# A change to a kernel

A Trainium2 kernel in Tile. Each change is traced through the code before it is run; then its result is given, and at the end why.

## The inputs

From the reference program:

~~~python
kernel_name = 'mk_decoder_preln_d2_seqx_r4_78df49'
~~~

The reference program's inputs, by name, type and shape:

~~~text
x: float32 [8, 256, 512]
ctx_2048: float32 [8, 256, 512]
mask_BxS2_ik0: int32 [8, 256]
L0_attn_w_qkv: float32 [1536, 512]
L0_attn_w_out: float32 [512, 512]
L0_attn_w_c1: float32 [128, 512]
L0_attn_w_c2: float32 [1, 128]
L0_xattn_Wq: float32 [512, 512]
L0_xattn_bq: float32 [512]
L0_xattn_Wk: float32 [512, 512]
L0_xattn_bk: float32 [512]
L0_xattn_Wv: float32 [512, 512]
L0_xattn_bv: float32 [512]
L0_xattn_Wo: float32 [512, 512]
L0_xattn_bo: float32 [512]
L0_xattn_ln_gamma: float32 [512]
L0_xattn_ln_beta: float32 [512]
L0_xattn_residual_scale: float32 []
L0_ffn_gate_weight: float32 [64, 512]
L0_ffn_Wg: float32 [64, 352, 512]
L0_ffn_Wu: float32 [64, 352, 512]
L0_ffn_Wd: float32 [64, 512, 352]
L0_ffn_Sg: float32 [704, 512]
L0_ffn_Su: float32 [704, 512]
L0_ffn_Sd: float32 [512, 704]
L1_attn_in_proj_w: float32 [1284, 512]
L1_attn_conv_w: float32 [768, 4]
L1_attn_conv_b: float32 [768]
L1_attn_dt_bias: float32 [4]
L1_attn_A_log: float32 [4]
L1_attn_D: float32 [4]
L1_attn_norm_w: float32 [512]
L1_attn_out_proj_w: float32 [512, 512]
L1_xattn_gamma: float32 []
L1_ffn_Wr: float32 [512, 8]
L1_ffn_br: float32 [8]
L1_ffn_W1: float32 [512, 2048]
L1_ffn_b1: float32 [2048]
L1_ffn_W2: float32 [2048, 512]
L1_ffn_b2: float32 [512]
L1_ffn_A1: float32 [8, 16, 512]
L1_ffn_B1: float32 [8, 2048, 16]
L1_ffn_A2: float32 [8, 16, 2048]
L1_ffn_B2: float32 [8, 512, 16]
~~~

## The kernel

This version passes the check below. Parts that the changes do not touch are left out, as marked.

~~~python
from contextlib import ExitStack
import numpy as np
import concourse.bass as bass
from concourse import mybir
F32 = mybir.dt.float32
I32 = mybir.dt.int32
U32 = mybir.dt.uint32
U8 = mybir.dt.uint8
BF16 = mybir.dt.bfloat16
AF = mybir.ActivationFunctionType
ALU = mybir.AluOpType
AX = mybir.AxisListType
PSUM = bass.MemoryType.PSUM
DRAM = bass.MemoryType.DRAM
P = 128
B, S, D = 8, 256, 512
T = B * S
NT = T // P
HC = D // P
LN_EPS = 1e-5
HD = 32
SCALE = HD**-0.5
NEG = -1e30
E0, M0, CAP, TOPK, NG, TG = 64, 352, 192, 6, 8, 3
MS, MB = 704, 118
EXPERT_BLOCKS = ((0, 128), (128, 112), (240, 112))
NSLOT = E0 * CAP
NSC = NSLOT // P
BAD = 16384
NH1, NST = 4, 128
E1, F1, R1 = 8, 2048, 16
LORA = 2.0
CONST_W = {
# ... lines 34 to 37 left out
NORM_W = {"sel": 56, "spread": HC * P}
COL_W = {"bq": 4, "bk": 4, "conv_b": 6, "conv_w": 24, "norm_w": 4, "b1": 16, "end": 1}
ROW_W = {
# ... lines 41 to 43 left out
SMALL_W = {"gate": HC * E0, "wr": HC * E1, "wdt": HC * NH1}
FFN_W = {"a1": HC * P, "b2l": D}
def offsets(widths):
    at, out = 0, {}
    for name, w in widths.items():
        out[name] = (at, at + w)
        at += w
    return out
class Decoder:
    def __init__(self, ctx, tc, a, out):
        self.tc, self.nc, self.a, self.out = tc, tc.nc, a, out
        self.cpool = ctx.enter_context(tc.tile_pool(name="const", bufs=1))
        self.xpool = ctx.enter_context(tc.tile_pool(name="x", bufs=1))
        self.wpool = ctx.enter_context(tc.tile_pool(name="w", bufs=8))
        self.dram = ctx.enter_context(tc.tile_pool(name="dram", bufs=1, space=DRAM))
    def pool(self, name, bufs=2):
        return self.tc.tile_pool(name=name, bufs=bufs, reuse_waits="tile")
    def psum(self, name):
        return self.tc.tile_pool(name=name, bufs=1, space=PSUM, reuse_waits="tile")
    def bank(self, tag):
        return self.ps.tile([P, 512], F32, tag=tag, name=tag, bufs=4 if tag == "sc" else 2)
    def weight(self, src, n, w, rows=P):
        t = self.wpool.tile([P, 2048], F32, tag="w", name="w")
        v = t[:rows, : n * w].rearrange("p (n w) -> p n w", n=n)
        self.nc.sync.dma_start(v, src)
        return v
    def pin(self, ins):
        return self.tc.keep_in_program_order(ins)
    def mm(self, out, lhs, rhs, start=True, stop=True):
        self.pin(self.nc.tensor.matmul(out, lhs, rhs, start=start, stop=stop))
    def load_constants(self):
        nc, a = self.nc, self.a
        c = self.cpool.tile([P, sum(CONST_W.values())], F32, name="c_const")
# ... lines 77 to 80 left out
        for i in range(NT):
            t = self.xpool.tile([P, D], F32, name=f"x{i}")
            nc.sync.dma_start(t, a["x"][i * P : (i + 1) * P, :])
            self.x.append(t)
        c = self.cpool.tile([P, sum(COL_W.values())], F32, name="c_cols")
        nc.sync.dma_start(c, a["cols"])
        self.col = {k: c[:, lo:hi] for k, (lo, hi) in offsets(COL_W).items()}
        c = self.cpool.tile([P, sum(ROW_W.values())], F32, name="c_rows")
        nc.sync.dma_start(c, a["rows"].partition_broadcast(P))
        self.row = {k: c[:, lo:hi] for k, (lo, hi) in offsets(ROW_W).items()}
        c = self.cpool.tile([P, sum(SMALL_W.values())], F32, name="c_small")
        nc.sync.dma_start(c, a["small"])
        self.small = {k: c[:, lo:hi] for k, (lo, hi) in offsets(SMALL_W).items()}
        self.nhalf = self.cpool.tile([P, 16], F32, name="c_nhalf")
        nc.vector.memset(self.nhalf, -0.5)
    def stage_constants(self, pool, name, widths):
        c = pool.tile([P, sum(widths.values())], F32, name=name)
        self.nc.sync.dma_start(c, self.a[name])
        return {k: c[:, lo:hi] for k, (lo, hi) in offsets(widths).items()}
    def rsqrt(self, pool, v, eps, tag):
        nc = self.nc
        n = v.shape[1]
        e = pool.tile([P, n], F32, tag=tag + "e", name=tag + "e")
        nc.vector.tensor_scalar(e, v, eps, None, ALU.add)
        r = pool.tile([P, n], F32, tag=tag + "r", name=tag + "r")
        nc.gpsimd.tensor_tensor(r, e, self.nhalf[:, :n], ALU.pow)
        return r
    def layernorm(self, pool, src, dst=None):
        nc = self.nc
        st = pool.tile([P, 6], F32, tag="ln_st", name="ln_st")
        nc.vector.bn_stats(st, src)
        mv = pool.tile([P, 2], F32, tag="ln_mv", name="ln_mv")
        nc.vector.bn_aggr(mv, st)
        r = self.rsqrt(pool, mv[:, 1:2], LN_EPS, "ln")
        if dst is None:
            dst = pool.tile([P, D], F32, tag="xn", name="xn", bufs=3)
        nc.vector.tensor_scalar(dst, src, mv[:, 0:1], r, ALU.subtract, ALU.mult)
        return dst
    def transpose(self, src, dst, n=HC):
        nc = self.nc
        t = self.bank("pt")
        for c in range(n):
            nc.tensor.transpose(t[:, c * P : (c + 1) * P], src[:, c * P : (c + 1) * P], self.ident)
        nc.any.tensor_copy(dst, t[:, : n * P].rearrange("p (c t) -> p c t", c=n))
    def project(self, out, lhs, rhs, n=HC):
        for c in range(n):
            self.nc.tensor.matmul(out, lhs(c), rhs(c), start=c == 0, stop=c == n - 1)
    def nan_clean(self, pool, src, tag, late=False, bufs=2):
        nc = self.nc
        shape = list(src.shape)
        fin = pool.tile(shape, U8, tag="fin", name="fin")
        nc.vector.tensor_scalar(fin, src, 0.0, 0.0, ALU.mult, ALU.is_equal)
        pos = pool.tile(shape, F32, tag="pos", name="pos", bufs=1)
        nc.gpsimd.tensor_scalar(pos, src, 0.0, 1e4, ALU.max, ALU.min)
        got = pool.tile(shape, F32, tag=tag, name=tag, bufs=bufs)
        nc.vector.tensor_scalar(got, src, 0.0, -1e4, ALU.min, ALU.max)
        (nc.gpsimd if late else nc.vector).tensor_tensor(got, got, pos, ALU.add)
        nc.vector.copy_predicated(got, fin, src)
        return got
    def diag(self, pool, r, n, tag="dg"):
        d = pool.tile([P, n, P], F32, tag=tag, name=tag, bufs=3)
        self.nc.gpsimd.tensor_tensor(
            d,
            self.ident.unsqueeze(1).to_broadcast([P, n, P]),
            r.unsqueeze(2).to_broadcast([P, n, P]),
            ALU.mult,
        )
        return d
    def l0_attention(self):
        nc, a = self.nc, self.a
        LEAD = 10
        W = 3 * P // 2
# ... lines 153 to 157 left out
        head = lambda j: slice(j * HD, (j + 1) * HD)
        half = lambda h: slice(h * S, (h + 1) * S)
        pairs = [i ^ 1 for i in range(32)]
        with ExitStack() as ctx:
# ... lines 162 to 164 left out
            bank = lambda: ps.tile([P, D], F32, tag="mm", name="mm", bufs=2)
            identb = one.tile([P, P], BF16, name="identb")
            nc.vector.tensor_copy(identb, self.ident)
            minus = one.tile([P, HC, P], BF16, name="minus")
# ... lines 169 to 174 left out
            def product(terms):
                for n, (out, lhs, rhs) in enumerate(terms):
                    self.mm(out, lhs, rhs, start=n == 0, stop=n == len(terms) - 1)
            def open_mm(out, lhs, rhs, start, stop):
                self.pin(nc.tensor.matmul(out, lhs, rhs, start=start, stop=stop, skip_group_check=True))
            def normal(b):
                made[b]["xn"] = [self.layernorm(pool, self.x[2 * b + i]) for i in range(2)]
            def turn(b):
                xnT = pool.tile([P, HC, S], F32, tag="xnT", name="xnT")
                for i, xn in enumerate(made[b]["xn"]):
                    t = bank()
                    for c in range(HC):
                        blk = slice(c * P, (c + 1) * P)
                        self.pin(nc.tensor.transpose(t[:, blk], xn[:, blk], self.ident))
                    nc.scalar.copy(xnT[:, :, i * P : (i + 1) * P], t.rearrange("p (c t) -> p c t", c=HC))
                made[b]["xnT"] = xnT
            def features(b, name, o):
# ... lines 192 to 201 left out
                got = pool.tile([P, D], F32, tag=f"{name}{o}", name=f"{name}{o}", bufs=3)
                nc.scalar.copy(got, t)
                turned = pool.tile([P, D], F32, tag="turned", name="turned")
# ... lines 205 to 209 left out
            def values(b, i):
                t = bank()
                product([(t, made[b]["xnT"][:, c, i * P : (i + 1) * P], wv[:, c, :]) for c in range(HC)])
                v = made[b][f"v{i}"] = pool.tile([P, D], F32, tag=f"v{i}", name=f"v{i}", bufs=3)
                nc.scalar.copy(v, t)
            def step(n):
# ... lines 216 to 218 left out
                if b1 < B:
                    g, h = divmod(s1, 2)
                    q, k, o = made[b1][f"q{g // 2}"], made[b1][f"k{g // 2}"], g % 2 * S
                    sc = ps.tile([P, 2, D], F32, tag="s", name="s")
# ... lines 223 to 225 left out
                if 0 <= n and b2 < B:
# ... lines 227 to 229 left out
                    st = ps.tile([P, 2, D], F32, tag="st", name="st")
# ... lines 231 to 236 left out
                if b1 < B:
                    if s1 == 0:
                        made[b1]["m"] = pool.tile([P, 2, 4, HC], F32, tag="m", name="m", bufs=6)
                    g, h = divmod(s1, 2)
                    for j in (2 * h, 2 * h + 1):
                        for i, (lo, hi) in enumerate(((0, P), (P, P + W))):
                            seen = pool.tile([P, W], F32, tag="seen", name="seen")
# ... lines 244 to 249 left out
                if 0 <= n and b2 < B:
# ... lines 251 to 256 left out
                    if h == 1:
                        made[b2][g] = pool.tile([P, 4, W + P], F32, tag="e", name="e", bufs=3)
# ... lines 259 to 261 left out
            def split(b):
                parts = pool.tile([P, 2, P], BF16, tag="parts", name="parts")
# ... lines 264 to 266 left out
                for n in range(3):
                    at = cols[:, :, :, n : n + 3 * HC : 3]
                    nc.vector.tensor_copy(at, m)
                    if n < 2:
                        rest = pool.tile([P, 2, 4, HC], F32, tag="m", name="m", bufs=6)
# ... lines 272 to 274 left out
            def turn_maxima(b):
                t = ps.tile([P, 2 * D], BF16, tag="mm", name="mt", bufs=2)
                for i in range(2):
                    self.pin(nc.tensor.transpose(t[:, i * P : (i + 1) * P], made[b]["parts"][:, i, :], identb))
                mT = made[b]["mT"] = pool.tile([P, S], BF16, tag="mT", name="mT")
                nc.scalar.copy(mT, t[:, :S])
            def outputs(b, g, which):
                w = made[b]
                e = w[g]
                if which == "acc":
                    if g % 2 == 0:
                        w["acc"] = ps.tile([P, D], F32, tag="acc", name="acc")
                    first, o, lhs = g % 2 == 0, g % 2 * S, lambda i, j: w[f"v{i}"][:, (4 * g + j) * HD : (4 * g + j + 1) * HD]
                else:
                    if g == 0:
                        w["sums"] = ps.tile([P, S], F32, tag="sums", name="sums")
# ... lines 291 to 297 left out
                if which == "acc" and g % 2 == 1:
                    w[f"o{g // 2}"] = o = pool.tile([P, D], F32, tag=f"o{g // 2}", name=f"o{g // 2}")
                    nc.scalar.copy(o, w["acc"])
                if which == "sums" and g == 3:
                    w["r"] = r = pool.tile([P, S], F32, tag="r", name="r")
                    nc.vector.reciprocal(r, w["sums"])
            def divide(b, o):
                w = made[b]
                t = bank()
                for h in range(2):
                    g = 2 * o + h
                    self.mm(t[:, half(h)], spread[:, g * P : (g + 1) * P], w["r"])
                nc.vector.tensor_tensor(w[f"o{o}"], w[f"o{o}"], t, ALU.mult)
            def result(b, i):
                w = made[b]
                t = bank()
                product([
                    (t, w[f"o{c // 2}"][:, c % 2 * S + i * P : c % 2 * S + (i + 1) * P], wo[:, c, :])
                    for c in range(HC)
                ])
                x = self.x[2 * b + i]
                nc.vector.tensor_tensor(x, x, t, ALU.add)
# ... lines 320 to 329 left out
            for n in range(-16, 8 * B + 18):
                if n >= -LEAD:
                    step(n)
                for lag, which in ((2, "acc"), (3, "sums")):
                    p = n - lag
                    if p >= 0 and p < 8 * B and p % 2 == 1:
                        outputs(p // 8, p % 8 // 2, which)
                for d, work in between[n % 8]:
                    if 0 <= n // 8 + d < B:
                        work(n // 8 + d)
    def l0_cross(self, front):
# ... lines 341 to 344 left out
        LO, HI = float(np.exp(np.float32(-50.0))), float(np.exp(np.float32(50.0)))
        head = lambda j: slice(j * HD, (j + 1) * HD)
        half = lambda h: slice(h * S, (h + 1) * S)
        with ExitStack() as ctx:
            one = ctx.enter_context(self.pool("b0c", 1))
            pool = ctx.enter_context(self.pool("b0"))
            ps = ctx.enter_context(self.psum("b0p"))
            bank = lambda: ps.tile([P, D], F32, tag="mm", name="mm", bufs=2)
            res = one.tile([P, 1], F32, name="res")
            nc.vector.tensor_scalar(res, self.row["res"], 0.0, 0.3, ALU.max, ALU.min)
            mi = one.tile([P, 2 * B], I32, name="mi")
            nc.sync.dma_start(mi, a["maskT"])
            upper = one.tile([P, 2 * B], F32, name="upper")
            nc.vector.tensor_copy(upper, mi)
            nc.vector.tensor_scalar(upper, upper, 0.5, HI, ALU.is_gt, ALU.mult)
            nc.vector.tensor_scalar(upper, upper, LO, None, ALU.max)
            at = self.stage_constants(one, "norm", NORM_W)
            sel, spread = at["sel"], at["spread"]
            made = {b: {} for b in range(B)}
            moe = front(one, pool, bank)
            def product(terms):
                for n, (out, lhs, rhs) in enumerate(terms):
                    self.mm(out, lhs, rhs, start=n == 0, stop=n == len(terms) - 1)
            def context(b):
                made[b]["ct"] = []
                for c in range(HC // 2):
                    t = pool.tile([P, 2 * S], F32, tag="raw", name="raw")
                    nc.sync.dma_start(
                        t.rearrange("p (c t) -> p c t", c=2),
                        a["ctxT"][2 * c * P : 2 * (c + 1) * P, half(b)].rearrange("(c p) t -> p c t", p=P),
                    )
                    made[b]["ct"].append(self.nan_clean(pool, t, f"ct{c}", True, 1))
            def normal(b):
                made[b]["xn"] = [pool.tile([P, D], F32, tag="xn", name="xn", bufs=3) for _ in range(2)]
                for i, xn in enumerate(made[b]["xn"]):
                    self.layernorm(pool, self.x[2 * b + i], xn)
            def turn(b):
                xnT = pool.tile([P, HC, S], F32, tag="xnT", name="xnT", bufs=1)
                for i, xn in enumerate(made[b]["xn"]):
                    t = bank()
                    for c in range(HC):
                        blk = slice(c * P, (c + 1) * P)
                        self.pin(nc.tensor.transpose(t[:, blk], xn[:, blk], self.ident))
                    nc.scalar.copy(xnT[:, :, i * P : (i + 1) * P], t.rearrange("p (c t) -> p c t", c=HC))
                made[b]["xnT"] = xnT
            def features(b, name, o):
                w, bias = (wq, "bq") if name == "q" else (wk, "bk")
                t = bank()
                raw = pool.tile([P, 2 * S], F32, tag="raw", name="raw")
                for h in range(2):
                    n = 2 * o + h
                    if name == "q":
                        src = [made[b]["xnT"][:, c, :] for c in range(HC)]
                    else:
                        src = [made[b]["ct"][c // 2][:, half(c % 2)] for c in range(HC)]
                    product([(t[:, half(h)], w[:, c, n * P : (n + 1) * P], src[c]) for c in range(HC)])
                for h in range(2):
                    n = 2 * o + h
                    nc.scalar.activation(
                        raw[:, half(h)], t[:, half(h)], AF.Identity, bias=self.col[bias][:, n : n + 1]
                    )
                made[b][f"{name}{o}"] = self.nan_clean(pool, raw, f"{name}{o}", True)
            def values(b, i):
                t = bank()
                ct = made[b]["ct"]
                product([
                    (t, ct[c // 2][:, c % 2 * S + i * P : c % 2 * S + (i + 1) * P], wv[:, c, :])
                    for c in range(HC)
                ])
                raw = pool.tile([P, D], F32, tag="raw", name="raw")
                nc.vector.tensor_tensor(raw, t, self.row["bv"], ALU.add)
                made[b][f"v{i}"] = self.nan_clean(pool, raw, f"v{i}", True)
            def scores(b, s):
                g, kc = divmod(s, 2)
                w, o = made[b], g % 2 * S
                q, k = w[f"q{g // 2}"], w[f"k{g // 2}"]
                if kc == 0:
                    w["st"] = ps.tile([P, 4, 2, S], F32, tag="st", name="st")
                st = w["st"]
                for j in range(4):
                    self.mm(st[:, j, kc, :], k[head(j), o + kc * P : o + (kc + 1) * P], q[head(j), o : o + S])
                e = pool.tile([P, 4, S], F32, tag="e", name="e", bufs=3)
                nc.scalar.activation(e, st[:, :, kc, :], AF.Exp, scale=SCALE)
                low = pool.tile([P, 4, S], F32, tag="low", name="low", bufs=1)
                nc.vector.tensor_scalar(low, e, 1.0, LO, ALU.min, ALU.max)
                nc.vector.scalar_tensor_tensor(e, e, 1.0, low, ALU.max, ALU.mult)
                nc.vector.tensor_scalar(e, e, upper[:, 2 * b + kc : 2 * b + kc + 1], None, ALU.min)
                w[s] = e
            def outputs(b, s):
                g, kc = divmod(s, 2)
                w = made[b]
                e = w.pop(s)
                if s % 4 == 0:
                    w["acc"] = ps.tile([P, D], F32, tag="acc", name="acc")
                if s == 0:
                    w["sums"] = ps.tile([P, S], F32, tag="sums", name="sums")
                for j in range(4):
                    h = slice((4 * g + j) * HD, (4 * g + j + 1) * HD)
                    self.mm(w["acc"][head(j), half(g % 2)], w[f"v{kc}"][:, h], e[:, j, :], kc == 0, kc == 1)
                for j in range(4):
                    self.mm(w["sums"][head(j), :], sel[:, 24 - 8 * g : 56 - 8 * g], e[:, j, :], s == 0, s == 7)
                if s % 4 == 3:
                    w[f"o{g // 2}"] = o = pool.tile([P, D], F32, tag=f"o{g // 2}", name=f"o{g // 2}", bufs=2 - g // 2)
                    nc.scalar.copy(o, w["acc"])
                if s == 7:
                    w["r"] = r = pool.tile([P, S], F32, tag="r", name="r", bufs=1)
                    nc.scalar.copy(r, w["sums"])
                    nc.vector.scalar_tensor_tensor(r, r, 1e-8, r, ALU.mult, ALU.add)
                    nc.vector.reciprocal(r, r)
            def divide(b, o):
                w = made[b]
                t = bank()
                for h in range(2):
                    g = 2 * o + h
                    self.mm(t[:, half(h)], spread[:, g * P : (g + 1) * P], w["r"])
                nc.vector.tensor_tensor(w[f"o{o}"], w[f"o{o}"], t, ALU.mult)
            def result(b, i):
# ... lines 462 to 467 left out
                raw = pool.tile([P, D], F32, tag="raw", name="raw")
                nc.vector.tensor_tensor(raw, t, self.row["bo"], ALU.add)
                d = self.nan_clean(pool, raw, "d")
                mu = pool.tile([P, 1], F32, tag="mu", name="mu")
# ... lines 472 to 474 left out
                var = pool.tile([P, 1], F32, tag="var", name="var")
# ... lines 476 to 518 left out
    def l0_moe(self, outer):
        nc, a = self.nc, self.a
        xn_d = self.dram.tile([T, D], F32, name="xn_d")
        y_d = self.dram.tile([NSLOT, D], F32, name="y_d")
        keep = outer.enter_context(self.pool("c0k", 1))
        topw = keep.tile([P, NT, 8], F32, name="topw")
        read = keep.tile([P, TOPK, NT], I32, name="read")
        slots = keep.tile([P, NSC], I32, name="slots")
# ... lines 527 to 530 left out
        def combine(pool, b):
            for i in (2 * b, 2 * b + 1):
                for k in range(TOPK):
                    y = pool.tile([P, D], F32, tag="ye", name="ye", bufs=6)
                    nc.gpsimd.indirect_dma_start(
                        y, None, y_d, bass.IndirectOffsetOnAxis(ap=read[:, k, i : i + 1], axis=0)
                    )
                    nc.vector.scalar_tensor_tensor(
                        self.x[i], y, topw[:, i, k : k + 1], self.x[i], ALU.mult, ALU.add
                    )
        return combine
    def l0_front(self, one, pool, bank, xn_d, topw, read, slots):
# ... lines 543 to 546 left out
        for n, name in (("g", "Sg"), ("u", "Su")):
            for c in range(2):
                t = self.wpool.tile([P, 2048], F32, tag="w", name="w")
# ... lines 550 to 555 left out
        for m in range(4, n_m):
            sd.append(one.tile([P, D], F32, name=f"sd{m}")[: rows(m), :])
            nc.sync.dma_start(sd[m], a["Sd"][m * MB : m * MB + rows(m), :])
        maps = [self.dram.tile([NSLOT, 1], I32, name=f"map{k}_d") for k in range(2)]
        by_lane = lambda m: m.rearrange("(p i) o -> p (i o)", p=P)
        zero = one.tile([P, NSC], I32, name="zero")
# ... lines 562 to 564 left out
        tok = one.tile([P, NT], I32, name="tok")
        nc.gpsimd.iota(tok, [[P, NT]], base=0, channel_multiplier=1)
        token = one.tile([P, NT], F32, name="token")
        nc.vector.tensor_copy(token, tok)
        nc.vector.tensor_scalar(token, token, 1.0, None, ALU.add)
        cum = one.tile([P, E0], F32, name="cum")
        nc.vector.memset(cum, 0.0)
        late = one.tile([P, E0], F32, name="late")
        nc.vector.memset(late, 0.0)
        work = {}
        def normal(b):
            work[b] = {"xn": [self.layernorm(pool, self.x[2 * b + i]) for i in range(2)]}
            for i, xn in enumerate(work[b]["xn"]):
                nc.sync.dma_start(xn_d[(2 * b + i) * P : (2 * b + i + 1) * P, :], xn)
        def turn(b):
            xnT = work[b]["xnT"] = pool.tile([P, HC, S], F32, tag="mT", name="mT", bufs=1)
            for i, xn in enumerate(work[b]["xn"]):
                t = bank()
                for c in range(HC):
                    blk = slice(c * P, (c + 1) * P)
                    self.pin(nc.tensor.transpose(t[:, blk], xn[:, blk], self.ident))
                nc.scalar.copy(xnT[:, :, i * P : (i + 1) * P], t.rearrange("p (c t) -> p c t", c=HC))
        def route(b):
            w = work[b]
            gate = self.small["gate"].rearrange("p (c e) -> p c e", c=HC)
            t = bank()
            lo = t[:, : 2 * E0].rearrange("p (i e) -> p i e", i=2)
            for i in range(2):
                for c in range(HC):
                    self.mm(lo[:, i, :], w["xnT"][:, c, i * P : (i + 1) * P], gate[:, c, :], c == 0, c == HC - 1)
            w["topi"] = topi = pool.tile([P, 2, 8], F32, tag="topi", name="topi")
            w["sel"] = self.l0_choose(pool, lo, topw[:, 2 * b : 2 * b + 2, :], topi)
        def slot(b):
            w = work[b]
            t = bank()
            pos = pool.tile([P, 2, E0], F32, tag="pos_e", name="pos_e", bufs=1)
# ... lines 601 to 608 left out
            past = pool.tile([P, 2, E0], F32, tag="past", name="past", bufs=1)
# ... lines 610 to 615 left out
            hit = pool.tile([P, 4, S], F32, tag="low", name="hit", bufs=1)
# ... lines 617 to 622 left out
            both = pool.tile([P, 2, TOPK], F32, tag="both", name="both")
            nc.vector.tensor_reduce(both, hit, AX.X, ALU.add)
            code = pool.tile([P, 2, TOPK], I32, tag="code", name="code")
# ... lines 626 to 636 left out
        def lanes(code, shape, tag, n=P):
            new = lambda name: pool.tile(shape, I32, tag=tag + name, name=tag + name)[:n]
            lane, col, write, far = (new(name) for name in ("lane", "col", "write", "far"))
            nc.vector.tensor_scalar(lane, code, P - 1, None, ALU.bitwise_and)
            nc.vector.tensor_scalar(col, code, 7, P - 1, ALU.logical_shift_right, ALU.bitwise_and)
            nc.vector.scalar_tensor_tensor(write, lane, float(NSC), col, ALU.mult, ALU.add)
            nc.vector.tensor_scalar(far, code, BAD, None, ALU.bitwise_and)
            nc.vector.tensor_tensor(write, write, far, ALU.add)
            return write
        def last():
# ... lines 647 to 649 left out
            who = pool.tile([P, 1], F32, tag="who", name="who")
            nc.vector.tensor_reduce(who[:E0], t[:E0, P : 2 * P], AX.X, ALU.max)
            nc.vector.tensor_scalar(who[:E0], who[:E0], -1.0, None, ALU.add)
            tok = pool.tile([P, 1], I32, tag="whoi", name="whoi")
            nc.vector.tensor_copy(tok[:E0], who[:E0])
            at = pool.tile([P, 1], F32, tag="at", name="at")
            nc.vector.tensor_scalar(at[:E0], t[:E0, :1], float(CAP), float(BAD), ALU.is_lt, ALU.mult)
            nc.vector.tensor_scalar(at[:E0], at[:E0], self.col["end"][:E0], None, ALU.add)
            code = pool.tile([P, 1], I32, tag="whoc", name="whoc")
# ... lines 659 to 664 left out
            parts = [pool.tile([P, NSC], I32, tag=f"part{k}", name=f"part{k}", bufs=1) for k in range(2)]
# ... lines 666 to 668 left out
        def hidden(b, m):
            w = work[b]
            if m == 0:
                w["hT"] = pool.tile([P, n_m, S], F32, tag="hT", name="hT", bufs=1)
# ... lines 673 to 680 left out
            act = pool.tile([P, S], F32, tag="act", name="act")
            nc.scalar.activation(act[:n], t[:n, :S], AF.Silu)
            nc.vector.tensor_tensor(w["hT"][:n, m, :], act[:n], t[:n, S:], ALU.mult)
        def down(b, i):
            t = bank()
            for m in range(n_m):
                self.mm(t, work[b]["hT"][: rows(m), m, i * P : (i + 1) * P], sd[m], m == 0, m == n_m - 1)
            x = self.x[2 * b + i]
            nc.vector.tensor_tensor(x, x, t, ALU.add)
# ... lines 690 to 693 left out
    def softmax(self, pool, logits, n, tag):
        nc = self.nc
        m = pool.tile([P, 1], F32, tag=tag + "m", name=tag + "m")
        nc.vector.tensor_reduce(m, logits, AX.X, ALU.max, negate=True)
        e = pool.tile([P, n], F32, tag=tag + "x", name=tag + "x")
        s = pool.tile([P, 1], F32, tag=tag + "s", name=tag + "s")
        nc.scalar.activation(e, logits, AF.Exp, bias=m, accum_out=s)
        r = pool.tile([P, 1], F32, tag=tag + "r", name=tag + "r")
        nc.vector.reciprocal(r, s)
        nc.vector.tensor_scalar(e, e, r, None, ALU.mult)
        return e
    def l0_choose(self, pool, logits, topw, topi):
# ... lines 706 to 708 left out
        new = lambda tag, w, dt=F32: pool.tile([P, 2, w], dt, tag=tag, name=tag, bufs=1)
# ... lines 710 to 741 left out
        sel = new("sel", E0)
# ... lines 743 to 746 left out
    def l0_experts(self, pool, xn_d, slots, y_d):
        nc, a = self.nc, self.a
        state = {}
        def gather(pair, n):
            w = state.setdefault(pair, {})
            if n == 0:
                w["xgT"] = pool.tile([P, HC, 2 * CAP], F32, tag="xgT", name="xgT")
            xg = pool.tile([P, D], F32, tag="xg", name="xg", bufs=6)
            i = 3 * pair + n
            nc.gpsimd.indirect_dma_start(
                xg, None, xn_d, bass.IndirectOffsetOnAxis(ap=slots[:, i : i + 1], axis=0)
            )
            w[n] = xg
        def turn(pair, n):
            w = state[pair]
            t = self.bank("pt")
            for c in range(HC):
                blk = slice(c * P, (c + 1) * P)
                self.pin(nc.tensor.transpose(t[:, blk], w[n][:, blk], self.ident))
            nc.any.tensor_copy(w["xgT"][:, :, n * P : (n + 1) * P], t.rearrange("p (c t) -> p c t", c=HC))
        def load(pair, h):
            e = 2 * pair + h
            w = state[pair]
            w["g", h] = self.weight(a["Wg"][e].rearrange("p (c m) -> p c m", c=HC), HC, M0)
            w["u", h] = self.weight(a["Wu"][e].rearrange("p (c m) -> p c m", c=HC), HC, M0)
            t = self.wpool.tile([P, 2048], F32, tag="w", name="w")
            wd = w["d", h] = t[:, : 3 * D].rearrange("p (n w) -> p n w", n=3)
            nc.sync.dma_start(wd[:, 0, :], a["Wd"][e, :P, :])
            nc.sync.dma_start(wd[:112, 1:, :], a["Wd"][e, P:, :].rearrange("(c p) o -> p c o", p=112))
            w["a", h] = pool.tile([P, 3, CAP], F32, tag="aT", name="aT", bufs=4)
        def hidden(pair, h, m):
# ... lines 778 to 786 left out
            act = pool.tile([P, CAP], F32, tag="act", name="act", bufs=3)
            nc.scalar.activation(act[:n_m], ps[:n_m, :CAP], AF.Silu)
            nc.vector.tensor_tensor(w["a", h][:n_m, m, :], act[:n_m], ps[:n_m, S : S + CAP], ALU.mult)
        def first(pair, h):
            w = state[pair]
            ps = self.bank("mm")
            for m, (_, n_m) in enumerate(EXPERT_BLOCKS):
                self.mm(ps, w["a", h][:n_m, m, :P], w["d", h][:n_m, m, :], m == 0, m == 2)
            e = 2 * pair + h
            y = pool.tile([P, D], F32, tag="yo", name="yo", bufs=4)
            nc.any.tensor_copy(y, ps)
            nc.sync.dma_start(y_d[e * CAP : e * CAP + P, :], y)
        def last(pair):
# ... lines 800 to 807 left out
            y = pool.tile([P, D], F32, tag="yo", name="yo", bufs=4)
# ... lines 809 to 816 left out
        late = []
# ... lines 818 to 835 left out
    def l1_mamba(self, combine):
# ... lines 837 to 846 left out
        with ExitStack() as ctx:
# ... lines 848 to 850 left out
            bank = lambda tag: ps.tile([P, D], F32, tag=tag, name=tag, bufs=4 if tag == "sc" else 2)
            ea = one.tile([P, NH1], F32, name="ea")
            nc.scalar.activation(ea, self.row["A_log"], AF.Exp)
            made = {b: {} for b in range(B)}
            def product(terms):
                for n, (out, lhs, rhs) in enumerate(terms):
                    self.mm(out, lhs, rhs, start=n == 0, stop=n == len(terms) - 1)
            def normal(b):
                made[b]["xn"] = [self.layernorm(pool, self.x[2 * b + i]) for i in range(2)]
            def turn(b):
                xnT = made[b]["xnT"] = pool.tile([P, HC, S], F32, tag="xnT", name="xnT")
                for i, xn in enumerate(made[b]["xn"]):
                    t = bank("pt")
                    for c in range(HC):
                        blk = slice(c * P, (c + 1) * P)
                        self.pin(nc.tensor.transpose(t[:, blk], xn[:, blk], self.ident))
                    nc.scalar.copy(xnT[:, :, i * P : (i + 1) * P], t.rearrange("p (c t) -> p c t", c=HC))
            def convolve(b, o):
                w = made[b]
                if o == 0:
                    w["xbc"] = pool.tile([P, 6, S], F32, tag="xbc", name="xbc")
                    w["cin"] = pool.tile([P, 6, S + 3], F32, tag="cin", name="cin")
# ... lines 873 to 882 left out
                for h in range(2):
                    n = 2 * o + h
                    tap = lambda k: self.col["conv_w"][:, 4 * n + k : 4 * n + k + 1]
                    acc = pool.tile([P, S], F32, tag="acc", name="acc", bufs=3)
# ... lines 887 to 892 left out
            def gate(b, i):
                w = made[b]
                t = bank("mm")
                product([(t, w["xnT"][:, c, i * P : (i + 1) * P], wz[:, c, :]) for c in range(HC)])
                z = w["z", i] = pool.tile([P, D], F32, tag=f"z{i}", name=f"z{i}")
                nc.scalar.activation(z, t, AF.Silu)
            def steps(b):
# ... lines 900 to 907 left out
                w["dA"] = pool.tile([P, 2, NH1], F32, tag="dA", name="dA")
# ... lines 909 to 911 left out
            def begin(b, i):
                w = made[b]
                tok = slice(i * P, (i + 1) * P)
                xb = pool.tile([P, 2, P], F32, tag="xb", name="xb")
# ... lines 916 to 920 left out
                tri = pool.tile(wide, F32, tag="tri", name="tri", bufs=1)
# ... lines 922 to 926 left out
                mT = pool.tile(wide, F32, tag="mT", name="mT")
                nc.vector.tensor_tensor(mT, heads(gram), each(self.le), ALU.mult)
                L = pool.tile(wide, F32, tag="L", name="L", bufs=1)
                nc.scalar.activation(L, heads(seg), AF.Exp)
                xdt = pool.tile(wide, F32, tag="xdt", name="xdt")
                nc.gpsimd.tensor_tensor(xdt, each(xb[:, 0, :]), across(w["dt"][:, i, :]), ALU.mult)
                nc.gpsimd.tensor_tensor(mT, mT, L, ALU.mult)
                y = pool.tile(wide, F32, tag="y", name="y")
                nc.gpsimd.tensor_tensor(y, each(xb[:, 0, :]), across(self.row["D"]), ALU.mult)
                pc = bank("pt")
                self.mm(pc[:, :NH1], self.le if i else self.gt, dA)
                dec = pool.tile([P, NH1], F32, tag="dec", name="dec")
                nc.scalar.activation(dec, pc[:, :NH1], AF.Exp)
                if i == 0:
                    left = pool.tile(wide, F32, tag="left", name="left", bufs=1)
# ... lines 942 to 944 left out
            def scan(b, i):
# ... lines 946 to 948 left out
                if i == 0:
                    pst = bank("sc")
                    self.mm(pst, w["bs"], w["left"].rearrange("p h n -> p (h n)"))
                    w["state"] = pool.tile(wide, F32, tag="state", name="state", bufs=1)
# ... lines 953 to 957 left out
                if i == 1:
# ... lines 959 to 961 left out
                    off = pool.tile(wide, F32, tag="off", name="off", bufs=1)
# ... lines 963 to 965 left out
                ms = pool.tile([P, NH1], F32, tag="ms", name="ms")
                sq = pool.tile([P, P], F32, tag="sq", name="sq")
# ... lines 968 to 971 left out
            def scale(b, i):
                y = made[b]["chunk", i][2]
                nc.vector.tensor_tensor(y, y, across(made[b]["gn", i]), ALU.mult)
            def flip(b, i):
                w = made[b]
                y = w["chunk", i][2]
                t = bank("pt")
                for h in range(NH1):
                    self.pin(nc.tensor.transpose(t[:, h * P : (h + 1) * P], y[:, h, :], self.ident))
                yT = w["yT", i] = pool.tile(wide, F32, tag="yT", name="yT")
                nc.vector.tensor_tensor(yT, heads(t), across(self.col["norm_w"]), ALU.mult)
            def result(b, i):
                yT = made[b]["yT", i]
                t = bank("mm")
                product([(t, yT[:, c, :], wo[:, c, :]) for c in range(HC)])
                x = self.x[2 * b + i]
                nc.vector.tensor_tensor(x, x, t, ALU.add)
# ... lines 989 to 998 left out
    def softplus(self, pool, ps):
        nc = self.nc
        t = lambda tag: pool.tile([P, 2, NH1], F32, tag=tag, name=tag)
# ... lines 1002 to 1017 left out
    def l1_cross(self):
        nc, a = self.nc, self.a
        LEAD = 12
        with ExitStack() as ctx:
# ... lines 1022 to 1024 left out
            identb = one.tile([P, P], BF16, name="identb")
            nc.vector.tensor_copy(identb, self.ident)
            minus = one.tile([P, P], BF16, name="minus")
# ... lines 1028 to 1032 left out
            def begin(u):
                b, i = divmod(u, 2)
                if i == 0:
                    vTs[b] = pool.tile([P, HC, S], F32, tag="vT", name="vT", bufs=3)
# ... lines 1037 to 1039 left out
                k = pool.tile([P, D], F32, tag="k", name="k", bufs=4)
                nc.sync.dma_start(k, a["ctx"][b * S + i * P : b * S + (i + 1) * P, :])
                q = pool.tile([P, D], F32, tag="q", name="q", bufs=4)
                self.layernorm(pool, self.x[2 * b + i], q)
                m = pool.tile([P, HC, 4], F32, tag="m", name="m", bufs=6)
                unit[u] = dict(q=q, k=k, m=m, e={})
            def first(g):
                w, c, h = unit[g // 8], g % 8 // 2, g % 2
                got = []
                for j in (2 * h, 2 * h + 1):
                    sc = ps.tile([P, D], F32, tag="s", name="s", bufs=3)
                    self.mm(sc, w["q"][head(j), c * P : (c + 1) * P], w["k"][head(j), :])
                    got.append((w["m"][:, c, j : j + 1], sc))
                return got
            def split(u):
                parts = pool.tile([P, HC, P], BF16, tag="parts", name="parts")
                nc.gpsimd.memset(parts, 0.0)
                cols = parts.rearrange("p c (j s) -> p c j s", j=4)
                m = unit[u]["m"]
                for n in range(3):
                    nc.vector.tensor_copy(cols[:, :, :, n], m)
                    if n < 2:
                        rest = pool.tile([P, HC, 4], F32, tag="m", name="m", bufs=6)
                        nc.vector.tensor_tensor(rest, m, cols[:, :, :, n], ALU.subtract)
                        m = rest
                unit[u]["parts"] = parts
            def turn(u):
                t = ps.tile([P, 2 * D], BF16, tag="s", name="mt", bufs=3)
                for c in range(HC):
                    self.pin(nc.tensor.transpose(t[:, c * P : (c + 1) * P], unit[u]["parts"][:, c, :], identb))
                mT = pool.tile([P, D], BF16, tag="mT", name="mT")
                nc.scalar.copy(mT, t[:, :D])
                unit[u]["mT"] = mT
            def second(t):
                w, kc, h = unit[t // 8], t % 8 // 2, 1 - t % 2
                if h == 1:
                    w["e"][kc] = pool.tile([P, 4, D], F32, tag="e", name="e", bufs=3)
                got = []
                for j in (2 * h, 2 * h + 1):
                    st = ps.tile([P, D], F32, tag="st", name="st", bufs=3)
# ... lines 1080 to 1085 left out
            def outputs(u, kc, which):
                w = unit[u]
                b, i = divmod(u, 2)
                if kc == 0:
                    w[which] = ps.tile([P, D if which == "acc" else P], F32, tag=which, name=which)
# ... lines 1091 to 1102 left out
            def end(u):
                w = unit.pop(u)
                acc = pool.tile([P, D], F32, tag="o", name="o")
                nc.scalar.activation(acc, w["acc"], AF.Copy, scale=self.row["gamma"])
                r = pool.tile([P, P], F32, tag="r", name="r")
                nc.vector.reciprocal(r, w["sums"])
                ending[u] = acc, r
            def quotient(u):
                acc, r = ending.pop(u)
                t = ps.tile([P, D], F32, tag="s", name="rb", bufs=3)
                for c in range(HC):
                    blk = slice(c * P, (c + 1) * P)
                    self.mm(t[:, blk], spread[:, blk], r)
                rb = pool.tile([P, D], F32, tag="rb", name="rb")
                nc.scalar.copy(rb, t)
                nc.gpsimd.tensor_tensor(acc, acc, rb, ALU.mult)
                nc.gpsimd.tensor_tensor(self.x[u], self.x[u], acc, ALU.add)
# ... lines 1120 to 1144 left out
    def l1_ffn(self):
        nc, a = self.nc, self.a
        NF = F1 // P
        G = 2 * P
# ... lines 1149 to 1153 left out
        with ExitStack() as ctx:
            one = ctx.enter_context(self.pool("f0c", 1))
            pool = ctx.enter_context(self.pool("f0"))
            b1 = one.tile([P, F1], F32, name="b1l")
            nc.sync.dma_start(b1, a["B1"])
            a2 = one.tile([P, NF, P], F32, name="a2l")
# ... lines 1160 to 1162 left out
            b2 = one.tile([P, D], F32, name="b2")
            nc.sync.dma_start(b2, a["b2"].partition_broadcast(P))
            for g in range(T // G):
                xnT = pool.tile([P, HC, G], F32, tag="xnT", name="xnT")
                hot = [pool.tile([P, G], F32, tag=f"hot{k}", name=f"hot{k}") for k in range(2)]
                wts = [pool.tile([P, G], F32, tag=f"wts{k}", name=f"wts{k}") for k in range(2)]
                wsum = pool.tile([P, 2], F32, tag="wsum", name="wsum")
# ... lines 1170 to 1177 left out
                for k in range(2):
                    t = pool.tile([P, G], F32, tag=f"t1{k}", name=f"t1{k}")
                    nc.vector.scalar_tensor_tensor(t, ps[:, :G], LORA, hot[k], ALU.mult, ALU.mult)
                    t1.append(t)
                mix = pool.tile([P, NF, G], F32, tag="mix", name="mix", bufs=1)
                pt2 = [self.bank("pt") for _ in range(2)]
                for f in range(NF):
# ... lines 1185 to 1187 left out
                    base = pool.tile([P, G], F32, tag="base", name="base")
                    nc.any.tensor_copy(base, ps[:, :G])
                    got = []
                    for k in range(2):
                        ps = self.bank("sc")
                        nc.tensor.matmul(ps[:, :G], b1[:, cols], t1[k], start=True, stop=True)
                        h = pool.tile([P, G], F32, tag=f"h{k}", name=f"h{k}")
# ... lines 1195 to 1201 left out
                for k in range(2):
                    t = pool.tile([P, G], F32, tag=f"t2{k}", name=f"t2{k}", bufs=1)
# ... lines 1204 to 1218 left out
    def l1_route(self, pool, xnT, hot, wts, wsum, tok):
        nc = self.nc
        wr = self.small["wr"].rearrange("p (c e) -> p c e", c=HC)
        ps = self.bank("mm")
        self.project(ps[:, :E1], lambda c: xnT[:, c, :], lambda c: wr[:, c, :])
        lg = pool.tile([P, E1], F32, tag="lg", name="lg")
        nc.vector.tensor_tensor(lg, ps[:, :E1], self.row["br"], ALU.add)
        probs = self.softmax(pool, lg, E1, "r1")
        top = pool.tile([P, 8], F32, tag="top", name="top")
        nc.vector.max(top, probs)
        ti = pool.tile([P, 8], U32, tag="ti", name="ti")
        nc.vector.max_index(ti, top, probs)
        tf = pool.tile([P, 8], F32, tag="tf", name="tf")
        nc.vector.tensor_copy(tf, ti)
        nc.vector.tensor_tensor(wsum, top[:, 0:1], top[:, 1:2], ALU.add)
        for k in range(2):
            oh = pool.tile([P, E1, R1], F32, tag="oh", name="oh")
# ... lines 1236 to 1246 left out
def decode(tc, a, out):
    with ExitStack() as ctx:
        d = Decoder(ctx, tc, a, out)
        d.load_constants()
        with ExitStack() as late:
            d.l0_attention()
            combine = d.l0_moe(late)
            d.l1_mamba(combine)
        d.l1_cross()
        with d.psum("ps2") as d.ps:
            d.l1_ffn()
def shape_constants():
# ... lines 1259 to 1268 left out
    parts = {
# ... lines 1270 to 1273 left out
        "cos": np.cos(ang), "sin": np.where(p % 2 == 0, -1.0, 1.0) * np.sin(ang),
        "sel": row((np.arange(56) // 8) == 3),
        "spread": np.concatenate([p == f // HD * HD + 8 * g for g in range(HC)], axis=1),
    }
    join = lambda names: np.concatenate([np.asarray(parts[k], np.float32) for k in names], axis=1)
    return {"const": join(CONST_W), "const0": join(STAGE0_W), "norm": join(NORM_W)}
def layouts(i):
    c = np.ascontiguousarray
    along = lambda v, w=1: v.reshape(-1, P, w).transpose(1, 0, 2).reshape(P, -1)
    feats = lambda w: w.reshape(HC, P, -1).transpose(1, 0, 2).reshape(P, -1)
    flat = lambda v: np.reshape(v, (1, -1))
    ctx = i["ctx_2048"].reshape(T, D)
    proj = i["L1_attn_in_proj_w"].T
    cols = {
        "bq": along(i["L0_xattn_bq"]), "bk": along(i["L0_xattn_bk"]),
        "conv_b": along(i["L1_attn_conv_b"]), "conv_w": along(i["L1_attn_conv_w"], 4),
        "norm_w": along(i["L1_attn_norm_w"]), "b1": along(i["L1_ffn_b1"]),
        "end": np.arange(1, P + 1, dtype=np.float32)[:, None] * CAP - 1,
    }
    rows = {
# ... lines 1294 to 1304 left out
    return {
        "x": c(i["x"].reshape(T, D)), "ctx": c(ctx), "ctxT": c(ctx.T), "maskT": c(i["mask_BxS2_ik0"].reshape(2 * B, P).T),
        **shape_constants(),
        "cols": np.concatenate([cols[k] for k in COL_W], axis=1),
        "rows": np.concatenate([flat(rows[k]) for k in ROW_W], axis=1),
        "small": np.concatenate([small[k] for k in SMALL_W], axis=1),
        "ffn": np.concatenate([ffn[k] for k in FFN_W], axis=1), "b2": flat(i["L1_ffn_b2"]),
# ... lines 1312 to 1321 left out
def kernel(**inputs):
# ... lines 1323 to 1328 left out
    for name, v in given.items():
        arrays[f"in_{name}"] = v
        aps[name] = nc.dram_tensor(f"in_{name}", v.shape, mybir.dt.from_np(v.dtype), kind="ExternalInput").ap()
    out = nc.dram_tensor("out", (T, D), F32, kind="ExternalOutput").ap()
# ... lines 1333 to 1337 left out
~~~

## The check

Each version is built for the chip and then run in the instruction-level simulator with its race detector on. The run must end, and the outputs must be finite and agree with the reference within bounds. A version can fail by a data race, a semaphore race, a deadlock, NaN or inf, wrong values, a read of memory that it has not written, or a refusal by the build. The simulator fills memory that was never written with NaN and refuses most reads of bytes that still belong to an earlier tile. Tile gives a tile its slot at its first write; tiles of one tag take their slots in the order in which the code first writes them, while other ready work may be reordered; a deadlock over slots is found when the kernel is built.

## Change 1, to the kernel above

~~~diff
--- before.py
+++ after.py
@@ -36,7 +36,7 @@
 }
 STAGE0_W = {"mask": 320, "keep": 320, "cos": S, "sin": S}
 NORM_W = {"sel": 56, "spread": HC * P}
-COL_W = {"bq": 4, "bk": 4, "conv_b": 6, "conv_w": 24, "norm_w": 4, "b1": 16, "end": 1}
+COL_W = {"bq": 4, "bk": 4, "conv_b": 6, "conv_w": 24, "norm_w": 4, "b1": 16, "end": 1, "low": 1}
 ROW_W = {
     "bv": D, "bo": D, "ln_g": D, "ln_b": D, "br": E1,
     "dt_bias": NH1, "A_log": NH1, "D": NH1, "res": 1, "gamma": 1,
@@ -125,16 +125,14 @@
     def project(self, out, lhs, rhs, n=HC):
         for c in range(n):
             self.nc.tensor.matmul(out, lhs(c), rhs(c), start=c == 0, stop=c == n - 1)
-    def nan_clean(self, pool, src, tag, late=False, bufs=2):
+    def nan_clean(self, pool, src, tag, bufs=2):
         nc = self.nc
         shape = list(src.shape)
         fin = pool.tile(shape, U8, tag="fin", name="fin")
         nc.vector.tensor_scalar(fin, src, 0.0, 0.0, ALU.mult, ALU.is_equal)
-        pos = pool.tile(shape, F32, tag="pos", name="pos", bufs=1)
-        nc.gpsimd.tensor_scalar(pos, src, 0.0, 1e4, ALU.max, ALU.min)
         got = pool.tile(shape, F32, tag=tag, name=tag, bufs=bufs)
-        nc.vector.tensor_scalar(got, src, 0.0, -1e4, ALU.min, ALU.max)
-        (nc.gpsimd if late else nc.vector).tensor_tensor(got, got, pos, ALU.add)
+        nc.vector.tensor_scalar(got, src, -1e4, 1e4, ALU.max, ALU.min)
+        nc.vector.scalar_tensor_tensor(got, src, self.col["low"], got, ALU.is_ge, ALU.mult)
         nc.vector.copy_predicated(got, fin, src)
         return got
     def diag(self, pool, r, n, tag="dg"):
@@ -349,7 +347,7 @@
             one = ctx.enter_context(self.pool("b0c", 1))
             pool = ctx.enter_context(self.pool("b0"))
             ps = ctx.enter_context(self.psum("b0p"))
-            bank = lambda: ps.tile([P, D], F32, tag="mm", name="mm", bufs=2)
+            bank = lambda: ps.tile([P, D], F32, tag="mm", name="mm", bufs=3)
             res = one.tile([P, 1], F32, name="res")
             nc.vector.tensor_scalar(res, self.row["res"], 0.0, 0.3, ALU.max, ALU.min)
             mi = one.tile([P, 2 * B], I32, name="mi")
@@ -373,7 +371,7 @@
                         t.rearrange("p (c t) -> p c t", c=2),
                         a["ctxT"][2 * c * P : 2 * (c + 1) * P, half(b)].rearrange("(c p) t -> p c t", p=P),
                     )
-                    made[b]["ct"].append(self.nan_clean(pool, t, f"ct{c}", True, 1))
+                    made[b]["ct"].append(self.nan_clean(pool, t, f"ct{c}", 1))
             def normal(b):
                 made[b]["xn"] = [pool.tile([P, D], F32, tag="xn", name="xn", bufs=3) for _ in range(2)]
                 for i, xn in enumerate(made[b]["xn"]):
@@ -403,7 +401,7 @@
                     nc.scalar.activation(
                         raw[:, half(h)], t[:, half(h)], AF.Identity, bias=self.col[bias][:, n : n + 1]
                     )
-                made[b][f"{name}{o}"] = self.nan_clean(pool, raw, f"{name}{o}", True)
+                made[b][f"{name}{o}"] = self.nan_clean(pool, raw, f"{name}{o}")
             def values(b, i):
                 t = bank()
                 ct = made[b]["ct"]
@@ -413,7 +411,7 @@
                 ])
                 raw = pool.tile([P, D], F32, tag="raw", name="raw")
                 nc.vector.tensor_tensor(raw, t, self.row["bv"], ALU.add)
-                made[b][f"v{i}"] = self.nan_clean(pool, raw, f"v{i}", True)
+                made[b][f"v{i}"] = self.nan_clean(pool, raw, f"v{i}")
             def scores(b, s):
                 g, kc = divmod(s, 2)
                 w, o = made[b], g % 2 * S
@@ -434,21 +432,29 @@
                 g, kc = divmod(s, 2)
                 w = made[b]
                 e = w.pop(s)
-                if s % 4 == 0:
+                if kc == 0:
                     w["acc"] = ps.tile([P, D], F32, tag="acc", name="acc")
-                if s == 0:
-                    w["sums"] = ps.tile([P, S], F32, tag="sums", name="sums")
-                for j in range(4):
-                    h = slice((4 * g + j) * HD, (4 * g + j + 1) * HD)
-                    self.mm(w["acc"][head(j), half(g % 2)], w[f"v{kc}"][:, h], e[:, j, :], kc == 0, kc == 1)
-                for j in range(4):
-                    self.mm(w["sums"][head(j), :], sel[:, 24 - 8 * g : 56 - 8 * g], e[:, j, :], s == 0, s == 7)
-                if s % 4 == 3:
-                    w[f"o{g // 2}"] = o = pool.tile([P, D], F32, tag=f"o{g // 2}", name=f"o{g // 2}", bufs=2 - g // 2)
-                    nc.scalar.copy(o, w["acc"])
+                acc = w["acc"]
+                for n, lhs in enumerate((
+                    lambda j: w[f"v{kc}"][:, (4 * g + j) * HD : (4 * g + j + 1) * HD],
+                    lambda j: sel[:, 24 - 8 * g : 56 - 8 * g],
+                )):
+                    for j in range(4):
+                        self.pin(nc.tensor.matmul(
+                            acc[head(j), half(n)], lhs(j), e[:, j, :], start=kc == 0 and n == 0, stop=kc == 1,
+                            skip_group_check=True,
+                        ))
+                if kc == 1:
+                    if g % 2 == 0:
+                        w[f"o{g // 2}"] = pool.tile([P, D], F32, tag=f"o{g // 2}", name=f"o{g // 2}", bufs=2 - g // 2)
+                    nc.scalar.copy(w[f"o{g // 2}"][:, half(g % 2)], acc[:, :S])
+                    if g == 0:
+                        w["r"] = pool.tile([P, S], F32, tag="r", name="r")
+                        nc.scalar.copy(w["r"], acc[:, S:])
+                    else:
+                        nc.vector.tensor_tensor(w["r"], w["r"], acc[:, S:], ALU.add)
                 if s == 7:
-                    w["r"] = r = pool.tile([P, S], F32, tag="r", name="r", bufs=1)
-                    nc.scalar.copy(r, w["sums"])
+                    r = w["r"]
                     nc.vector.scalar_tensor_tensor(r, r, 1e-8, r, ALU.mult, ALU.add)
                     nc.vector.reciprocal(r, r)
             def divide(b, o):
@@ -1289,6 +1295,7 @@
         "conv_b": along(i["L1_attn_conv_b"]), "conv_w": along(i["L1_attn_conv_w"], 4),
         "norm_w": along(i["L1_attn_norm_w"]), "b1": along(i["L1_ffn_b1"]),
         "end": np.arange(1, P + 1, dtype=np.float32)[:, None] * CAP - 1,
+        "low": np.full((P, 1), -np.inf, np.float32),
     }
     rows = {
         "bv": i["L0_xattn_bv"], "bo": i["L0_xattn_bo"], "ln_g": i["L0_xattn_ln_gamma"],
~~~

### Trace

1. Hunks in order.
 - `COL_W` gains `"low": 1`; `c_cols` widens by one column.
 - `nan_clean` loses `late` and tag `pos`; its middle becomes a clamp plus a `scalar_tensor_tensor` with `self.col["low"]`.
 - `bank` in `l0_cross`: tag `mm` goes from 2 to 3 PSUM buffers.
 - `context`, `features`, `values`: calls drop `True`.
 - `outputs`: tag `sums` goes; `acc` is taken per `g`, columns 0..255 holding products and 256..511 holding sums; `o0`/`o1` are written by halves; `r` is gathered over `g`, with 2 buffers instead of 1.
 - `layouts`: `cols["low"]` is a [128,1] column of -inf.

2. Column bytes. Widths are 4+4+6+24+4+16+1+1 = 60, so `low` is [59:60]. `layouts` joins `[cols[k] for k in COL_W]`, the same dictionary order, and `nc.sync.dma_start(c, a["cols"])` fills all of `c_cols` before the layers run. `low` is therefore written, under that name, before `self.col["low"]` is read. The lines in `kernel` that turn `layouts` into arrays are partly left out; `v.shape` sizes the DRAM tensor, so width follows the data.

3. `nan_clean` by value. Is each case the same as before?
 - Finite 3.0: `fin` is 3.0*0.0 == 0.0, so 1; `copy_predicated` writes src. Same.
 - +inf: inf*0 is NaN, `fin` 0; clamp gives 1e4; inf >= -inf is 1; result 1e4. The old form gave 1e4 + 0.
 - -inf: clamp -1e4; -inf >= -inf is 1; result -1e4. Same.
 - NaN: the old code reached 0 only if max(NaN, 0) yields the constant. Under that rule the clamp gives a finite number, NaN >= -inf is 0, and the product is a zero. Same up to sign.
 The -inf is used only as a comparison operand, never multiplied, so it leaves no NaN behind it.

4. Operand legality. `scalar_tensor_tensor(got, src, low, got, ...)`: src is the SBUF tile `raw` in every printed call, `got` is SBUF, `low` is a [P,1] fp32 pointer scalar, which the Trainium skill's VectorE page allows. All start at partition 0, so no pair starts in different quadrants. The output covers in1 exactly, element on element, and the clamp that wrote `got` is an earlier Vector instruction on which Tile makes the dependency.

5. -inf as stored data. Could the load itself be refused as non-finite? The check asks for finite outputs, and the constant tile is not an output. Whether the simulator also objects to an infinity arriving by DMA is not shown by any printed line; it stays an open risk, not a finding.

6. PSUM space. Before: `st` [P,4,2,256] fp32 is 8 KiB, 4 banks; `acc` 1; `sums` 1 KiB padded to 1 bank; `mm` 2: total 8. After: 4 + 1 + 3 = 8. The old printed total already filled all banks, so no unprinted tag can be hiding in that pool. It fits exactly.

7. Written bits in `acc`. First trip, g=0, s=0 (kc=0): n=0, j=0 writes acc[0:32, 0:256] with start=True. The Trainium skill's PSUM page says this clears bits over the whole bank on the quadrants written, here quadrant 0 alone, as `head(j)` is 32 partitions. j=1..3 clear quadrants 1..3. Then n=1, j=0..3 writes columns 256..511 with start=False: bits are clear, so it overwrites. s=1 (kc=1): start is False throughout and both halves add. Could n=1 of j=0 run ahead of n=0 of j=3? They are different quadrants, and `self.pin` keeps the order anyway. Middle trip g=2 takes a new `acc` and clears again; the last, s=7, adds with stop=True. No start occurs while a sum in that quadrant is open. `skip_group_check=True` covers the group check, as `open_mm` also has it.

8. Sums value. `sel` is one on columns 24..31. The slice 24-8g..56-8g puts ones at local columns 8g..8g+7, so group g fills rows 8g..8g+7 of each quadrant and writes zeros in the other rows. g=0 copies acc[:, S:] to `r`; g=1,2,3 add. Row 8 of quadrant 0 gets 0, then sums(g=1), then 0, 0. This equals the old accumulation over s=0..7. `spread` selects p == f//32*32 + 8g, matching those rows. At s=7 the add comes first in code, then the 1e-8 step and the reciprocal.

9. Two readers of one bank. ScalarE copies acc[:, :S] while VectorE adds acc[:, S:], both in one bank and all quadrants; the PSUM page says read against read collides too. Tile serializes any same-bank pair of two engines within a tensor, and both reads are of the one tile `acc`. The add has a single PSUM input, `r` being SBUF.

10. `acc` reuse. One buffer: acc(g+1), first written at kc=0, waits for both readers of acc(g). Those readers need only matmuls already issued, plus slots of `o` and `r`. So the question moves to those slots.

11. `r` slots. r(b) is first written at s=1 rather than s=7. With 2 buffers, r(b+1) at s=1 has its own slot even if `divide(b, .)` comes later; r(b+2) needs `divide(b, 1)` done, a whole batch later. `divide` cannot precede s=7, as before the change `w["r"]` did not exist until then.

12. `o` slots. `o0` moves from s=3 to s=1 with 2 buffers: o0(b+2) needs result(b). `o1` keeps one buffer and moves from s=7 to s=5 (g=2, kc=1). If `result(b, 1)` were issued after `outputs(b+1, 6)`, the ScalarE copy would wait on it, acc(g=3) would wait on the copy, and pinned TensorE order would close a cycle. The old code required result(b) done before the `o1` copy at s=7 of b+1; the new one needs it done before the copy at s=5, and so before s=6's matmuls. The schedule lines are left out, so the two-step margin cannot be counted; no printed line shows a cycle.

13. Halves of `o`. half(0) is written at g even, half(1) at g odd, together 512 columns before `divide` reads half by half's union. Rows: four quadrants, 128. Nothing unwritten is read.

14. SBUF. `pos` frees 2 KiB, `r` adds 1 KiB, `c_cols` 4 bytes: net less.

15. Weighing. Arithmetic, bits, banks and first writes close. The riskiest new access is the start=False matmul into acc[:, 256:512], closed by `start=kc == 0 and n == 0` running first on each quadrant. The open risks are the earlier `o1` slot and the stored -inf; neither follows from a printed line. A pass is the forecast.

Verdict before the run: it passes the check (chance of passing: 69 in 100).

### Result

The version produced NaN or inf.

~~~text
NonfiniteError: in_cols has 128 nonfinite elements, 1.6666666666666667%
~~~

## Trying a fix

The message counts 128 nonfinite elements, 1.6666666666666667%, in `in_cols`. The widths in `COL_W` sum to 60, so the array holds 128 * 60 = 7680 elements, and 128/7680 is that share: exactly the column that `np.full((P, 1), -np.inf, np.float32)` adds. Step 5 left this as an open risk; the input is refused for its content. A large finite bound would pass the refusal, but then `is_ge` is 0 for -inf too, and -inf would become zero rather than -1e4. The repair tried here separates NaN from both infinities with finite constants. In `nan_clean`, taking `min` with 1e4 first sends NaN to 1e4; a following `min` with max(src, 0) turns that into 0. No column is then needed, and no other printed input carries an infinity.

~~~diff
--- before.py
+++ after.py
@@ -37,5 +37,5 @@
 STAGE0_W = {"mask": 320, "keep": 320, "cos": S, "sin": S}
 NORM_W = {"sel": 56, "spread": HC * P}
-COL_W = {"bq": 4, "bk": 4, "conv_b": 6, "conv_w": 24, "norm_w": 4, "b1": 16, "end": 1, "low": 1}
+COL_W = {"bq": 4, "bk": 4, "conv_b": 6, "conv_w": 24, "norm_w": 4, "b1": 16, "end": 1}
 ROW_W = {
     "bv": D, "bo": D, "ln_g": D, "ln_b": D, "br": E1,
@@ -132,6 +132,6 @@
         nc.vector.tensor_scalar(fin, src, 0.0, 0.0, ALU.mult, ALU.is_equal)
         got = pool.tile(shape, F32, tag=tag, name=tag, bufs=bufs)
-        nc.vector.tensor_scalar(got, src, -1e4, 1e4, ALU.max, ALU.min)
-        nc.vector.scalar_tensor_tensor(got, src, self.col["low"], got, ALU.is_ge, ALU.mult)
+        nc.vector.tensor_scalar(got, src, 1e4, -1e4, ALU.min, ALU.max)
+        nc.vector.scalar_tensor_tensor(got, src, 0.0, got, ALU.max, ALU.min)
         nc.vector.copy_predicated(got, fin, src)
         return got
@@ -1296,5 +1296,4 @@
         "norm_w": along(i["L1_attn_norm_w"]), "b1": along(i["L1_ffn_b1"]),
         "end": np.arange(1, P + 1, dtype=np.float32)[:, None] * CAP - 1,
-        "low": np.full((P, 1), -np.inf, np.float32),
     }
     rows = {
~~~

With the column gone, `in_cols` holds only what passed before. NaN gives min(0, 1e4) = 0, -inf gives min(0, -1e4) = -1e4, +inf gives min(inf, 1e4) = 1e4, and finite values come from `copy_predicated`. This rests on the same NaN rule for `min` and `max` as the old code. Instruction and buffer counts stay. The refused input hid everything later in the run, so the reshaped `acc` remains the main risk. Chance of passing: 80 in 100.

The patched version passed the check.

The pass confirms that an `in_cols` without the -inf column is accepted, and that the `acc`, `o1` and `r` changes run clean together with it; it was not run on a chip. The patch cures the fault: no infinity is stored, and the new `min` and `max` pair adds no instruction. It gives up only the `low` column with its comparison. The run does not show that a NaN or an infinity reached `nan_clean`.

## Why change 1 failed

The message names an input array, `in_cols`, and the rule that fits it is that an input array holding a nonfinite element and loaded whole, as this one is by `nc.sync.dma_start(c, a["cols"])`, is rejected for its content, even where the kernel only compares against that element. The stored column alone accounts for the count, with no instruction needed to produce it. Before the change, `nan_clean` used finite immediates alone, so it asked for no such column.

By the code, -inf served only as the operand of `ALU.is_ge`, whose 0 or 1 then multiplies a clamped number. Nothing printed shows it harming a chip; the objection is the checker's. The failing version's arithmetic on a chip is not run.

The trace in hindsight. Step 5 went wrong. It asked whether "the load itself" could be "refused as non-finite", answered that "the constant tile is not an output", and left "an open risk, not a finding"; step 15 then forecast a pass. It leaned on the check's demand for finite outputs, though the failure list says "NaN or inf" without that limit. Step 15's remark that neither risk follows from a printed line is false of the stored -inf, which the diff prints. `kernel` stores each entry of `given` as `arrays[f"in_{name}"]`; the lines that make `given` are left out, but the message's name fits.

Step 12's possible cycle through `o1` is no fault here: the patched version keeps those `outputs` lines and passed. Step 13's halves and step 2's 60 columns recount correctly. Step 3's closing claim that the -inf "leaves no NaN behind it" concerns the arithmetic and does not bear on the input.

To carry over. When a change adds a constant to the host-side arrays, check that every stored element is finite, even if the kernel only compares against it; this check rejected an input holding -inf.
